# A change to a kernel

A Trainium2 kernel in raw Bass. Each change is traced through the code before it is run; then its result is given, and at the end why.

## The inputs

From the reference program:

~~~python
kernel_name = 'mk_prb_d1_jaxref_r8_51bd08'
~~~

The reference program's inputs, by name, type and shape:

~~~text
L0_attn_x: float32 [16, 256, 128]
L0_attn_W_q: float32 [128, 128]
L0_attn_W_k: float32 [128, 128]
L0_attn_W_v: float32 [128, 128]
L0_attn_W_o: float32 [128, 128]
L0_attn_gn_weight: float32 [128]
L0_attn_gn_bias: float32 [128]
L0_ffn_norm_w: float32 [128]
L0_ffn_w_macro: float32 [4, 128]
L0_ffn_w_micro: float32 [4, 2, 128]
L0_ffn_w1: float32 [8, 256, 128]
L0_ffn_w2: float32 [8, 128, 256]
~~~

## The kernel

This version passes the check below. Parts that the changes do not touch are left out, as marked.

~~~python
from contextlib import ExitStack
import concourse.bass as bass
from concourse import mybir
F32 = mybir.dt.float32
F32R = mybir.dt.float32r
ALU = mybir.AluOpType
ACT = mybir.ActivationFunctionType
AX_X = mybir.AxisListType.X
P = 128
B, T, D = 16, 256, 128
H = 16
DH = D // H
GH = 4
G = H // GH
TB = T // P
ITEM = 512
TI = ITEM // P
NI = B * T // ITEM
SLOTS = 2 * NI
E = 8
NG, PG = 4, 2
F = 256
FC = F // P
K = E * FC
LAG = 3
RING = 4
NR = NG + E
# ... lines 28 to 35 stand in the diff
                  ("qdecay", GH * T), ("kdecay", T), ("kdecay_tok", P), ("qdecay_plain", P),
                  ("headmask", P), ("causal", P), ("headmean", P)):
    CONST[_name] = (_at, _at + _w)
# ... lines 39 to 46 stand in the diff
GN_OPS = 10
def constants():
    import numpy as np
    c = np.zeros((P, NCONST), np.float32)
    def put(name, a):
        lo, hi = CONST[name]
        c[:, lo:hi] = np.asarray(a, np.float64).reshape(a.shape[0], -1)
# ... lines 54 to 56 left out
    t = np.arange(T)[None, :]
# ... lines 58 to 62 left out
    put("kdecay_tok", (g ** -np.arange(P)[None, :]).T)
# ... lines 64 to 67 left out
    put("qdecay_plain", q[:, P:T])
    put("earlier", np.tile((np.arange(NG)[:, None] > np.arange(NG)[None, :]).astype(float)[None], (P, 1, 1)))
    put("wins_needed", np.tile(np.arange(NG)[None] - 1.0, (P, 1)))
    put("minus_half", np.full((P, 8), -0.5))
# ... lines 72 to 77 stand in the diff
    eng.wait_ge(sem, value)
def program(nc, x, w_q, w_k, w_v, w_o, gn_weight, gn_bias, norm_w, w_macro, w_micro, w1, w2, const, out):
    z_dram = nc.dram_tensor("z_rounds", (2 * NI * ITEM, D), F32, kind="Internal").ap()
    xa_dram = nc.dram_tensor("x_plus_attn", (B * T, D), F32, kind="Internal").ap()
    c_dram = nc.dram_tensor("combine", (SLOTS * E * TI, P), F32, kind="Internal").ap()
    x_rows = x.rearrange("b t d -> (b t) d")
    out_rows = out.rearrange("b t d -> (b t) d")
    def item_rows(rows, i):
        return rows[bass.ds(i * ITEM, ITEM), :].rearrange("(t p) d -> p t d", p=P)
    def batch_rows(rows, b):
        return rows[bass.ds(b * T, T), :].rearrange("(t p) d -> p t d", p=P)
    with ExitStack() as ctx:
        def sb(name, shape, dt=F32):
            return ctx.enter_context(nc.sbuf_tensor(name, shape, dt))
        def bank(name):
            return ctx.enter_context(nc.psum_tensor(name, [P, 512], F32))
        def sem(name):
            return ctx.enter_context(nc.semaphore(name))
        cst = sb("cst", [P, NCONST])
        def const_of(name):
            return cst[:, CONST[name][0]:CONST[name][1]]
        ident = const_of("ident")
        vecs = sb("vecs", [P, 3])
# ... lines 101 to 106 stand in the diff
        w1hi = sb("w1hi", [P, K, P], F32R)
# ... lines 108 to 121 stand in the diff
        rstd = sb("rstd", [P, TI])
        zhi = sb("zhi", [P, 2, ITEM], F32R)
        zlo = sb("zlo", [P, 2, ITEM], F32R)
        lgT = sb("lgT", [P, ITEM])
        logit = sb("logit", [P, TI, NR])
        rt = sb("rt", [P, 24, TI * NG])
        beats = sb("beats", [P, 3, TI, NG, NG])
        combine = sb("combine_tok", [P, NG, PG, TI])
        combine_T = sb("combine_T", [E * TI, P])
        cbc = sb("cbc", [P, 2, E, ITEM])
        hf = sb("hf", [P, RING, ITEM])
# ... lines 133 to 139 left out
        xt = sb("xt", [P, TB, D])
# ... lines 141 to 155 left out
        ynT = sb("ynT", [P, T])
        xa_out = sb("xa_out", [P, TB, D])
        up = [bank(f"up{n}") for n in range(2)]
        down = [bank(f"down{n}") for n in range(2)]
        m0, m1, pp, yy = bank("m0"), bank("m1"), bank("pp"), bank("yy")
        wbank = up + down
# ... lines 162 to 179 stand in the diff
        s_whi = sem("s_whi")
        s_wlo = sem("s_wlo")
        s_ln = sem("s_ln")
        s_ln_step = sem("s_ln_step")
        s_ln_var = sem("s_ln_var")
        s_ln_pow = sem("s_ln_pow")
# ... lines 186 to 225 left out
        s_gn_ms = sem("s_gn_ms")
        s_gn_pow = sem("s_gn_pow")
        s_yn = sem("s_yn")
# ... lines 229 to 237 stand in the diff
                slot(it * 2 + 1, 1, second=True)
                slot(it * 2 + 2, 0, second=True)
            for i in range(SLOTS - 1 - 2 * pairs_alone, SLOTS - 1):
                slot(i, i % 2, second=True)
            slot(SLOTS - 1, 1, second=True, last=True)
# ... lines 243 to 278 stand in the diff
                    sp.wait_ge(s_xa_stored, (i - NI) * 32 + 32)
                    sp.dma_start(xa_in[:], item_rows(xa_dram, i - NI)).then_inc(s_xa_in, 16)
            def finish_store(i, second):
                if second:
                    sp.wait_ge(s_fin_out, at(i - NI, 1, 1))
                else:
                    sp.wait_ge(s_fin_sum, at(i, 1, 1))
                dst = item_rows(out_rows, i - NI) if second else item_rows(z_dram, i + NI)
                sp.dma_start(dst, res[:]).then_inc(s_z_stored, 16)
# ... lines 288 to 294 stand in the diff
                    sp.wait_ge(s_xT, at(i, 1, 1))
                    if first:
                        sp.wait_ge(s_z_stored, 16)
                    sp.dma_start(xt[:], batch_rows(z_dram, i + 1)).then_inc(s_xt, 16)
# ... lines 299 to 318 stand in the diff
        def _(pe):
            pe.wait_ge(s_const0, 16)
            def weights(n):
# ... lines 322 to 340 stand in the diff
                pe.wait_ge(s_zn, at(j, 1, 1))
                wait(pe, s_cT_sb, at(j, 1, 0))
                for t in range(TI):
                    mm = pe.transpose(pp[:, t * P:(t + 1) * P], zn[:, t, :], ident)
                mm.then_inc(s_zT, 1)
            def prep_logits(j, par):
                pe.wait_ge(s_zlo, at(j, 1, 1))
                pe.matmul(pp[:, :], rhi[:], zhi[:, par, :], start=True, stop=False)
                pe.matmul(pp[:, :], rlo[:], zhi[:, par, :], start=False, stop=False)
                pe.matmul(pp[:, :], rhi[:], zlo[:, par, :], start=False, stop=True).then_inc(s_lgT, 1)
            def prep_logits_back(j):
                pe.wait_ge(s_lgT_sb, at(j, 1, 1))
                for t in range(TI):
                    mm = pe.transpose(pp[:, t * P:(t + 1) * P], lgT[:, t * P:(t + 1) * P], ident)
                mm.then_inc(s_logit, 1)
            def prep_combine(j):
                pe.wait_ge(s_router, at(j, ROUTER_OPS, ROUTER_OPS))
                pe.transpose(pp[0:E * TI, 0:P], combine[:].rearrange("p g k t -> p (g k t)"), ident)\
                    .then_inc(s_cT, 1)
            def expert_up(i, par, k):
                if k == 0:
                    pe.wait_ge(s_zlo, at(i, 1, 1))
                wait(pe, s_hhi, at(i, K, k - 1))
# ... lines 364 to 366 left out
                pe.matmul(o, w1hi[:, k, :], zlo[:, par, :], start=False, stop=True).then_inc(s_up, 1)
            def expert_down(i, k):
                e, first = k // FC, k % FC == 0
                pe.wait_ge(s_hlo, at(i, K, k + 1))
                if first:
                    wait(pe, s_prod, at(i, E, e - 1))
# ... lines 373 to 375 left out
                pe.matmul(o, w2hi[:, k, :], hlo[:, k % RING, :], start=False, stop=not first)\
                    .then_inc(s_down, 1)
            def finish(i, par):
                pe.wait_ge(s_acc, at(i, E - 1, E - 1))
                pe.wait_ge(s_logit_sb, min(i + 3, SLOTS) if isinstance(i, int) else at(i, 1, 3))
                for t in range(TI):
                    mm = pe.transpose(pp[:, t * P:(t + 1) * P], acc[:, par, t * P:(t + 1) * P], ident)
                mm.then_inc(s_fin, 1)
            def ret_transpose(i):
                if isinstance(i, int) and i == 0:
                    pe.wait_ge(s_ln, 1)
# ... lines 387 to 393 stand in the diff
            def ret_qk(i):
                pe.wait_ge(s_xT_sb, at(i, 1, 1))
                pe.matmul(m1[:, 0:T], wT[:, 0, :], xT[:], start=True, stop=True)
                pe.matmul(m1[:, T:2 * T], wT[:, 1, :], xT[:], start=True, stop=True).then_inc(s_qk, 1)
            def ret_vk(i):
                for t in range(TB):
                    mm = pe.matmul(m0[:, t * T:(t + 1) * T], xT[:, t * P:(t + 1) * P],
                                   wT[:, 1:3, :].rearrange("p a n -> p (a n)"), start=True, stop=True)
                mm.then_inc(s_vk, 1)
# ... lines 403 to 407 left out
            def ret_score(i, t, g):
# ... lines 409 to 414 left out
                rows = slice(32 * g, 32 * g + 32)
                pe.matmul(o[:, :], kT[rows, t * P:(t + 1) * P], qblk[rows, :, t * P:(t + 1) * P],
                          start=True, stop=True, tile_position=(32 * g, 0)).then_inc(s_score, 1)
            def ret_av(i, t):
                pe.wait_ge(s_A, at(i, TB * G, (t + 1) * G))
                o = yy[:, t * P:(t + 1) * P]
                if t == 0:
                    wait(pe, s_wo_sb, at(i, 1, 0))
                else:
                    pe.matmul(o, state[:], q1[:], start=True, stop=False, skip_group_check=True)
                for h in range(GH):
                    for g in range(G):
                        mm = pe.matmul(yy[32 * g:32 * g + 32, t * P:(t + 1) * P],
# ... lines 428 to 430 left out
                mm.then_inc(s_av, 1)
            def ret_head_mean(i):
                pe.wait_ge(s_gn, at(i, GN_OPS, 6))
                pe.matmul(yy[:, T:T + 2], const_of("headmean"), ghm[:], start=True, stop=True)\
                    .then_inc(s_gn_ps, 1)
            def ret_out(i):
                pe.wait_ge(s_yn, at(i, 1, 1))
                for t in range(TB):
# ... lines 439 to 460 stand in the diff
                        expert_down(i, k - LAG)
                    elif not first:
                        expert_down(i - 1, k - LAG + K)
                    if k == 0:
                        ret_transpose(i)
                    if k == 1:
                        ret_qk(i)
                    if k == 2:
                        ret_vk(i)
                    if k == 1 and not first:
                        ret_head_mean(i - 1)
                    if k == 4:
# ... lines 473 to 478 stand in the diff
                        if k == 5:
                            prep_logits(i + 1, 1 - par)
                        if k == 6:
                            prep_logits_back(i + 1)
                    if k == 9 and not first:
                        finish(i - 1, 1 - par)
                    if 5 <= k < 5 + TB * G:
                        ret_score(i, (k - 5) // G, (k - 5) % G)
                    if k == 10:
                        ret_av(i, 0)
                    if k == 14:
                        ret_av(i, 1)
                    if k == 13 and not last:
                        if not first:
                            pe.wait_ge(s_fin_sum, at(i, 1, 0))
                        prep_combine(i + 1)
            slots_of(pe, slot)
            for k in range(K - LAG, K):
                expert_down(SLOTS - 1, k)
            ret_head_mean(B - 1)
            ret_out(B - 1)
# ... lines 500 to 523 stand in the diff
                act.wait_ge(s_zT, at(j, 1, 1))
                wait(act, s_up, at(j, K, -K))
                act.activation(zhi[:, par, :], pp[:, :], ACT.Copy, scale=norm_col).then_inc(s_zhi, 1)
# ... lines 527 to 529 left out
            def router_tanh(j):
                act.wait_ge(s_router, at(j, ROUTER_OPS, 5))
                act.activation(rt[:, 6, :], rt[:, 5, :], ACT.Tanh, scale=0.5).then_inc(s_tanh, 1)
                act.activation(rt[:, 7, :], rt[:, 3, :], ACT.Abs).then_inc(s_tanh, 1)
                act.wait_ge(s_tanh, at(j, 3, 2))
                act.activation(rt[:, 8, :], rt[:, 7, :], ACT.Tanh, scale=0.5).then_inc(s_tanh, 1)
            def prep_combine(j):
                act.wait_ge(s_cT, at(j, 1, 1))
                wait(act, s_c_stored, at(j, 16, 0))
                act.activation(combine_T[:], pp[0:E * TI, 0:P], ACT.Copy).then_inc(s_cT_sb, 1)
            def hidden(i, k):
                act.wait_ge(s_up, at(i, K, k + 1))
                wait(act, s_hlo, at(i, K, k + 1 - RING))
                act.activation(hf[:, k % RING, :], up[k % 2][:, :], ACT.Silu).then_inc(s_hf, 1)
                wait(act, s_down, at(i, K, k + 1 - RING))
                act.activation(hhi[:, k % RING, :], up[k % 2][:, :], ACT.Silu).then_inc(s_hhi, 1)
            def ret_xT(i):
                act.wait_ge(s_xT, at(i, 1, 1))
                wait(act, s_vk, at(i, 1, 0))
                act.activation(xT[:], m0[:, 0:T], ACT.Copy).then_inc(s_xT_sb, 1)
            def ret_v(i):
                act.wait_ge(s_vk, at(i, 1, 1))
                wait(act, s_av, at(i, TB, 0))
                for t in range(TB):
                    src = m0[:, t * T + P:(t + 1) * T].rearrange("p (g h d) -> p g h d", g=G, h=GH)
                    flat = vpad[:, t].rearrange("p g h a d -> p g (h a) d")[:, :, ::GH + 1, :]
                    act.activation(flat, src, ACT.Copy).then_inc(s_v_sb, 1)
                act.activation(v0[:], m0[:, P:T], ACT.Copy).then_inc(s_v_sb, 1)
            def ret_norm(i):
                act.wait_ge(s_gn, at(i, GN_OPS, GN_OPS))
# ... lines 560 to 580 stand in the diff
                        ret_xT(i)
                    if k == 2:
# ... lines 583 to 588 stand in the diff
                        if k == 5:
                            prep_logits(i + 1)
                        if k == 8:
                            router_tanh(i + 1)
                        if k == 13:
                            prep_combine(i + 1)
            slots_of(act, slot)
# ... lines 596 to 635 stand in the diff
            dve.memset(rlo[:].bitcast(F32), 0.0).then_inc(s_zero, 1)
            dve.memset(vpad[:].rearrange("p t g h a d -> p (t g h a d)"), 0.0).then_inc(s_zero, 1)
            def prep_mean_square(j):
# ... lines 639 to 641 left out
                dve.tensor_scalar(ms[:, 1, :], ms[:, 0, :], 1.0 / D, RMS_EPS, ALU.mult, ALU.add)\
                    .then_inc(s_ms, 1)
            def prep_low(j, par):
                dve.wait_ge(s_zhi, at(j, 1, 1))
                dve.scalar_tensor_tensor(out=zlo[:, par, :], in0=pp[:, :], scalar=norm_col,
# ... lines 647 to 658 left out
            def router(j, part):
                m = logit[:, :, 0:NG]
                u = logit[:, :, NG:NR].rearrange("p t (g k) -> p t g k", k=PG)
                def need(n):
                    dve.wait_ge(s_router, at(j, ROUTER_OPS, n))
                if part == 0:
# ... lines 665 to 674 left out
                    dve.tensor_tensor(row(5), m, wide(one(0)), ALU.subtract).then_inc(s_router, 1)
# ... lines 676 to 678 left out
                    dve.tensor_tensor(beats[:, 1], beats[:, 0], early, ALU.mult).then_inc(s_router, 1)
                if part == 1:
                    need(6)
                    dve.tensor_tensor(beats[:, 2], beats[:, 1], beats[:, 1].rearrange("p t i j -> p t j i"),
                                      ALU.subtract).then_inc(s_router, 1)
# ... lines 684 to 704 left out
                if part == 3:
                    need(14)
                    dve.tensor_tensor(row(16), row(15), row(10), ALU.mult).then_inc(s_router, 1)
# ... lines 708 to 710 left out
                    dve.tensor_tensor(row(21), row(16), row(12), ALU.mult).then_inc(s_router, 1)
                    need(17)
                    dve.scalar_tensor_tensor(out=one(19), in0=one(17), scalar=TOPK_EPS, in1=one(18),
                                             op0=ALU.mult, op1=ALU.add).then_inc(s_router, 1)
                if part == 4:
                    need(19)
                    dve.tensor_tensor(row(20), row(14), wide(one(19)), ALU.mult).then_inc(s_router, 1)
# ... lines 718 to 720 left out
                    dve.tensor_tensor(row(23), row(21), row(22), ALU.mult).then_inc(s_router, 1)
                    need(22)
                    wait(dve, s_cT, at(j, 1, 0))
                    picked = combine[:].rearrange("p g k t -> p k t g")
                    dve.tensor_tensor(picked[:, 0], row(23), row(4), ALU.mult).then_inc(s_router, 1)
                    need(23)
                    dve.tensor_tensor(picked[:, 1], row(23), picked[:, 0], ALU.subtract)\
                        .then_inc(s_router, 1)
            def low(i, k):
                dve.wait_ge(s_hhi, at(i, K, k + 1))
                wait(dve, s_down, at(i, K, k + 1 - RING))
                dve.tensor_tensor(hlo[:, k % RING, :], hf[:, k % RING, :],
# ... lines 733 to 740 stand in the diff
                    dst = prod[:, e % 2, :]
                dve.tensor_tensor(dst, down[e % 2][:, :], cbc[:, par, e, :], ALU.mult).then_inc(s_prod, 1)
# ... lines 743 to 749 stand in the diff
                if second:
                    dve.wait_ge(s_fin_sum, at(i, 1, 1))
                    dve.wait_ge(s_xa_in, at(i - NI, 16, 16))
                    dve.tensor_tensor(flat, flat, xa_in[:].rearrange("p t d -> p (t d)"), ALU.add)\
                        .then_inc(s_fin_out, 1)
            def ret_qk(i):
                dve.wait_ge(s_qk, at(i, 1, 1))
                wait(dve, s_av, at(i, TB, 0))
                dve.tensor_tensor(qblk[:], m1[:, 0:T].unsqueeze(1).broadcast_to([P, GH, T]),
                                  const_of("qdecay").rearrange("p (h t) -> p h t", h=GH), ALU.mult)\
                    .then_inc(s_qk_sb, 1)
                dve.tensor_tensor(q1[:], m1[:, P:T], const_of("qdecay_plain"), ALU.mult).then_inc(s_qk_sb, 1)
                dve.tensor_tensor(kT[:], m1[:, T:2 * T], const_of("kdecay"), ALU.mult).then_inc(s_qk_sb, 1)
            def ret_k0(i):
                dve.wait_ge(s_v_sb, at(i, V_COPIES, V_COPIES))
                dve.tensor_tensor(k0[:], m0[:, 0:P], const_of("kdecay_tok"), ALU.mult).then_inc(s_k0, 1)
# ... lines 766 to 769 left out
            def ret_mask(i, n):
                dve.wait_ge(s_score, at(i, TB * G, n + 1))
                t, g = n // G, n % G
                src = (m0, m1)[g % 2][:, :].rearrange("p (h q) -> p h q", h=GH)
                dve.tensor_tensor(A[:, t, g], src, const_of("causal").unsqueeze(1).broadcast_to([P, GH, P]),
                                  ALU.mult).then_inc(s_A, 1)
            def ret_stats(i):
                dve.wait_ge(s_av, at(i, TB, TB))
                dve.bn_stats(gst[:], yy[:, 0:T]).then_inc(s_gn, 1)
                dve.wait_ge(s_gn, at(i, GN_OPS, 1))
                me, ve, mo, vo = gst[:, 1:2], gst[:, 2:3], gst[:, 4:5], gst[:, 5:6]
                dve.tensor_scalar(ghm[:, 0:1], me, mo, 0.5, ALU.add, ALU.mult).then_inc(s_gn, 1)
                dve.tensor_tensor(gsq[:, 0:1], me, me, ALU.mult).then_inc(s_gn, 1)
                dve.tensor_scalar(gsq[:, 1:2], ve, vo, 1.0 / T, ALU.add, ALU.mult).then_inc(s_gn, 1)
                dve.wait_ge(s_gn, at(i, GN_OPS, 3))
                dve.scalar_tensor_tensor(out=gsq[:, 2:3], in0=mo, scalar=mo, in1=gsq[:, 0:1],
                                         op0=ALU.mult, op1=ALU.add).then_inc(s_gn, 1)
                dve.wait_ge(s_gn, at(i, GN_OPS, 5))
                dve.scalar_tensor_tensor(out=ghm[:, 1:2], in0=gsq[:, 2:3], scalar=0.5, in1=gsq[:, 1:2],
                                         op0=ALU.mult, op1=ALU.add).then_inc(s_gn, 1)
            def ret_var(i):
                dve.wait_ge(s_gn_ps, at(i, 1, 1))
                dve.tensor_copy(gmv[:], yy[:, T:T + 2]).then_inc(s_gn_mean, 1)
                dve.wait_ge(s_gn_mean, at(i, 1, 1))
                dve.tensor_tensor(gv[:, 0:1], gmv[:, 0:1], gmv[:, 0:1], ALU.mult).then_inc(s_gn, 1)
                dve.wait_ge(s_gn, at(i, GN_OPS, 7))
                dve.scalar_tensor_tensor(out=gv[:, 1:2], in0=gmv[:, 1:2], scalar=LN_EPS, in1=gv[:, 0:1],
                                         op0=ALU.add, op1=ALU.subtract).then_inc(s_gn, 1)
            def ret_affine(i):
                dve.wait_ge(s_gn_pow, at(i, 1, 1))
                dve.tensor_tensor(gv[:, 2:3], gst[:, 0:1], gnw_col, ALU.mult).then_inc(s_gn, 1)
                dve.wait_ge(s_gn, at(i, GN_OPS, 9))
                dve.tensor_tensor(gst[:, 1:2], gmv[:, 0:1], gv[:, 2:3], ALU.mult).then_inc(s_gn_ms, 1)
                dve.wait_ge(s_gn_ms, at(i, 1, 1))
                dve.tensor_tensor(gv[:, 3:4], gnb_col, gst[:, 1:2], ALU.subtract).then_inc(s_gn, 1)
            def ret_residual(i):
                dve.wait_ge(s_wo, at(i, 1, 1))
                dve.wait_ge(s_xres, at(i, 16, 16))
# ... lines 808 to 835 stand in the diff
                        if k >= 4:
                            weigh(i, par, (k - 4) // 2)
                        elif not first:
                            weigh(i - 1, 1 - par, E - 2 + k // 2)
                    if k == 0 and not last:
                        prep_mean_square(i + 1)
                    if k == 1:
                        ret_qk(i)
                    if k == 2 and not first:
                        ret_var(i - 1)
                    if k == 4 and not first:
                        ret_affine(i - 1)
                    if k == 2:
                        ret_k0(i)
                    if k == 4:
                        ret_state(i)
                    if k == 3 and not last:
                        prep_low(i + 1, 1 - par)
                    if k == 7 and not first:
                        ret_residual(i - 1)
                    if 5 <= k < 5 + TB * G:
                        ret_mask(i, k - 5)
                    if not last:
                        if k == 6:
                            prep_logits(i + 1)
                        if 7 <= k < 12:
# ... lines 862 to 869 stand in the diff
            ret_affine(B - 1)
            weigh(SLOTS - 1, 1, E - 2)
            weigh(SLOTS - 1, 1, E - 1)
            ret_residual(B - 1)
            finish(SLOTS - 1, True)
        @block.gpsimd
        def _(pool):
# ... lines 877 to 888 stand in the diff
                else:
                    pool.wait_ge(s_zt, at(j - 2, 16, 16))
                wait(pool, s_zT, at(j, 1, 0))
                pool.tensor_tensor(zn[:], source(j)[:], source(j)[:], ALU.mult).then_inc(s_sq, 1)
            def prep_norm(j):
                pool.wait_ge(s_ms, at(j, 2, 2))
                pool.tensor_tensor(rstd[:], ms[:, 1, :], half[:, 0:TI], ALU.pow).then_inc(s_rstd, 1)
                pool.wait_ge(s_rstd, at(j, 1, 1))
                pool.tensor_tensor(zn[:], source(j)[:], rstd[:].unsqueeze(2).broadcast_to([P, TI, D]), ALU.mult)\
                    .then_inc(s_zn, 1)
            def add(i, par, e):
                pool.wait_ge(s_prod, at(i, E, e + 1))
                if e > 1:
                    pool.wait_ge(s_acc, at(i, E - 1, e - 1))
                pool.tensor_tensor(acc[:, par, :], acc[:, par, :], prod[:, e % 2, :], ALU.add)\
                    .then_inc(s_acc, 1)
# ... lines 905 to 916 stand in the diff
                    add(i - 1, 1 - par, E - 2)
                if not last:
                    prep_norm(i + 1)
                if not first:
                    group_norm(i - 1)
# ... lines 922 to 929 stand in the diff
            add(SLOTS - 1, 1, E - 2)
            add(SLOTS - 1, 1, E - 1)
_INS = ["L0_attn_x", "L0_attn_W_q", "L0_attn_W_k", "L0_attn_W_v", "L0_attn_W_o", "L0_attn_gn_weight",
# ... lines 933 to 950 left out
~~~

## The check

Each version is built for the chip and then run in the instruction-level simulator with its race detector on. The run must end, and the outputs must be finite and agree with the reference within bounds. A version can fail by a data race, a semaphore race, a deadlock, NaN or inf, wrong values, a read of memory that it has not written, or a refusal by the build. The simulator fills memory that was never written with NaN and refuses most reads of bytes that still belong to an earlier tile. The race detector takes semaphore waits and drains, with what follows from them, as order. Queue order serves between TensorE's matmuls and transposes, except in the row-tile case below; on another engine it does not order a compute instruction's write after an earlier compute instruction's read, whatever the distance. It also counts as data races, when nothing orders them, two engines on one PSUM bank and 32-partition quadrant, reads included; two matmuls from different row tiles of one tiling mode into one bank and quadrant; and two Pool instructions in which different Q7 cores both read or both write the same 16 partitions, the cores being counted from each operand's start partition. A wait on an engine's compute instruction covers its earlier compute instructions. Most reads of SBUF or PSUM bytes last written under another tensor's name are refused, padding included.

## Change 1, to the kernel above

~~~diff
--- before.py
+++ after.py
@@ -28,8 +28,7 @@
 LN_EPS = 1e-5
 RMS_EPS = 1e-6
 TOPK_EPS = 1e-9
-LNC = NI
-LNT = B * T // P // LNC
+LNBUF = 4
 CONST = {}
 _at = 0
 for _name, _w in (("ident", P), ("earlier", NG * NG), ("wins_needed", NG), ("minus_half", 8),
@@ -39,8 +38,10 @@
     _at += _w
 NCONST = _at
 NFIRST = CONST["qdecay"][0]
+WPROJ = 1 + K // 4
 WGROUPS = 2 + 2 * K // 4
-LN_BEFORE = 3
+LN_OPS = TI + 6
+CBC_PARTS = 4
 ROUTER_OPS = 24
 V_COPIES = 3
 QK_OPS = 3
@@ -72,6 +73,8 @@
     return c
 def at(i, per_slot, nth):
     return i * per_slot + nth
+def block_of(n):
+    return (n - 1 if n < WPROJ else n - WPROJ - 1) * 4
 def wait(eng, sem, value):
     if isinstance(value, int) and value <= 0:
         return
@@ -101,6 +104,7 @@
         norm_col, gnw_col, gnb_col = (vecs[:, n:n + 1] for n in range(3))
         wnat = sb("wnat", [P, 4, D])
         rnat = sb("rnat", [NR, D])
+        spare = sb("spare", [P, 1])
         wT = sb("wT", [P, 4, D])
         rhi = sb("rhi", [P, P], F32R)
         rlo = sb("rlo", [P, P], F32R)
@@ -108,14 +112,14 @@
         w1lo = sb("w1lo", [P, K, P], F32R)
         w2hi = sb("w2hi", [P, K, P], F32R)
         w2lo = sb("w2lo", [P, K, P], F32R)
-        xall = sb("xall", [P, LNC, LNT, D])
+        xln = sb("xln", [P, LNBUF, TI, D])
         w1nat = sb("w1nat", [P, K, D])
         w2nat_sb = sb("w2nat", [P, E, F])
         w2nat = w2nat_sb[:]
         def w2nat_block(c):
             return w2nat_sb[:, c // FC, (c % FC) * P:(c % FC + 1) * P]
-        stats = sb("stats", [P, LNC, LNT, 6])
-        ln = sb("ln", [P, LNC, 6, LNT])
+        stats = sb("stats", [P, TI, 6])
+        ln = sb("ln", [P, 6, TI])
         zt = sb("zt", [P, TI, D])
         zn = sb("zn", [P, TI, D])
         ms = sb("ms", [P, 2, TI])
@@ -162,18 +166,21 @@
         s_const0 = sem("s_const0")
         s_const = sem("s_const")
         s_vecs = sem("s_vecs")
+        s_vecs2 = sem("s_vecs2")
         s_wnat = sem("s_wnat")
         s_rnat = sem("s_rnat")
         s_w1nat = sem("s_w1nat")
         s_w2nat = sem("s_w2nat")
-        s_xall = [sem(f"s_xall{n}") for n in range(LNC)]
+        s_xln = sem("s_xln")
         s_zt = sem("s_zt")
         s_xt = sem("s_xt")
         s_xres = sem("s_xres")
         s_base = sem("s_base")
         s_xa_in = sem("s_xa_in")
         s_cbc = sem("s_cbc")
+        s_cbc_first = [sem(f"s_cbc_first{n}") for n in range(CBC_PARTS)]
         s_z_stored = sem("s_z_stored")
+        s_piece_stored = sem("s_piece_stored")
         s_xa_stored = sem("s_xa_stored")
         s_c_stored = sem("s_c_stored")
         s_wtp = sem("s_wtp")
@@ -229,9 +236,14 @@
         s_wo = sem("s_wo")
         s_wo_sb = sem("s_wo_sb")
         s_zero = sem("s_zero")
+        def buf_of(c, par):
+            return xln[:, c] if isinstance(c, int) else xln[:, 1 - par]
         def slots_of(eng, slot, pairs_alone=0):
             slot(0, 0, first=True)
-            with eng.Fori(0, NI // 2) as it:
+            with eng.Fori(0, NI // 4) as it:
+                slot(it * 2 + 1, 1, norm=True)
+                slot(it * 2 + 2, 0, norm=True)
+            with eng.Fori(NI // 4, NI // 2) as it:
                 slot(it * 2 + 1, 1)
                 slot(it * 2 + 2, 0)
             with eng.Fori(NI // 2, NI - 1 - pairs_alone) as it:
@@ -243,36 +255,41 @@
         block = ctx.enter_context(nc.Block())
         @block.sync
         def _(sp):
-            x_pieces = x_rows.rearrange("(c t p) d -> c p t d", c=LNC, p=P)
-            z_pieces = z_dram[0:B * T, :].rearrange("(c t p) d -> c p t d", c=LNC, p=P)
-            sp.dma_start(xall[:, 0], x_pieces[0]).then_inc(s_xall[0], 16)
+            def load_piece(c, par):
+                sp.dma_start(buf_of(c, par), item_rows(x_rows, c)).then_inc(s_xln, 16)
+            def store_piece(c, par):
+                sp.wait_ge(s_ln, at(c, 1, 1))
+                stored = s_z_stored if isinstance(c, int) and c == 0 else s_piece_stored
+                sp.dma_start(item_rows(z_dram, c), buf_of(c, par)).then_inc(stored, 16)
+            load_piece(0, 0)
             sp.dma_start(cst[:, 0:NFIRST], const[:, 0:NFIRST]).then_inc(s_const0, 16)
             for n, w in enumerate((w_q, w_k, w_v, w_o)):
                 sp.dma_start(wnat[:, n, :], w).then_inc(s_wnat, 16)
-            sp.dma_start(xall[:, 1], x_pieces[1]).then_inc(s_xall[1], 16)
+            sp.wait_ge(s_xln, 16)
+            load_piece(1, 0)
             sp.dma_start(cst[:, NFIRST:], const[:, NFIRST:]).then_inc(s_const, 16)
-            for n in range(2, LNC):
-                sp.dma_start(xall[:, n], x_pieces[n]).then_inc(s_xall[n], 16)
+            for c in (2, 3):
+                sp.wait_ge(s_xln, at(c, 16, 0))
+                load_piece(c, 0)
             sp.dma_start(xres[:], batch_rows(x_rows, 0)).then_inc(s_xres, 16)
-            def store_piece(n):
-                sp.wait_ge(s_ln, n + 1)
-                sp.dma_start(z_pieces[n], xall[:, n]).then_inc(s_z_stored, 16)
-            store_piece(0)
-            def load_item(j, stored):
+            store_piece(0, 0)
+            def load_item(j):
                 sp.wait_ge(s_zn, at(j, 1, 0))
-                sp.wait_ge(s_z_stored, stored * 16)
                 sp.dma_start(zt[:], item_rows(z_dram, j)).then_inc(s_zt, 16)
-            def spread(j, par, prods):
+            def spread(j, par, prods, signals):
                 sp.wait_ge(s_cT_sb, at(j, 1, 1))
                 rows = c_dram[bass.ds(j * (E * TI), E * TI), :]
                 sp.dma_start(rows, combine_T[:]).then_inc(s_c_stored, 16)
                 wait(sp, s_prod, prods)
-                sp.wait_ge(s_c_stored, at(j, 16, 16))
-                flat = rows.rearrange("(o r) p -> o (r p)", o=1).broadcast_to([P, E * ITEM])
-                sp.dma_start(cbc[:, par].rearrange("p e t -> p (e t)"), flat).then_inc(s_cbc, 16)
-            spread(0, 0, 0)
-            for n in range(1, LN_BEFORE):
-                store_piece(n)
+                sp.wait_ge(s_c_stored, (j + 1) * 16)
+                flat = rows.rearrange("(o r) p -> o (r p)", o=1)
+                dst = cbc[:, par].rearrange("p e t -> p (e t)")
+                step = E * ITEM // len(signals)
+                for n, signal in enumerate(signals):
+                    cols = slice(n * step, (n + 1) * step)
+                    sp.dma_start(dst[:, cols], flat[:, cols].broadcast_to([P, step])).then_inc(signal, 16)
+            spread(0, 0, 0, s_cbc_first)
+            store_piece(1, 0)
             def finish_loads(i, second):
                 sp.dma_start(base[:], item_rows(z_dram, i)).then_inc(s_base, 16)
                 if second:
@@ -288,7 +305,11 @@
             def store_retention(b):
                 sp.wait_ge(s_wo_sb, at(b, 1, 1))
                 sp.dma_start(batch_rows(xa_dram, b), xa_out[:]).then_inc(s_xa_stored, 16)
-            def slot(i, par, first=False, second=False, last=False):
+            def slot(i, par, first=False, norm=False, second=False, last=False):
+                if norm:
+                    c = i + 3
+                    sp.wait_ge(s_piece_stored, at(c, 16, -32))
+                    load_piece(c, par)
                 if not first:
                     finish_loads(i - 1, second)
                 if not last:
@@ -299,20 +320,33 @@
                 if not first:
                     store_retention(i - 1)
                     sp.dma_start(xres[:], batch_rows(x_rows, i)).then_inc(s_xres, 16)
-                if not last and not (isinstance(i, int) and i == SLOTS - 2):
-                    load_item(i + 2, LN_BEFORE if first else LNC + i - 1)
                 if first:
-                    for n in range(LN_BEFORE, LNC):
-                        store_piece(n)
-                else:
+                    store_piece(2, 0)
+                    sp.wait_ge(s_piece_stored, 32)
+                    load_item(2)
+                elif norm:
+                    j = i + 2
+                    sp.wait_ge(s_piece_stored, at(j, 16, 0))
+                    load_item(j)
+                elif not last and not (isinstance(i, int) and i == SLOTS - 2):
+                    j = i + 2
+                    sp.wait_ge(s_piece_stored, 16 * (NI - 1))
+                    sp.wait_ge(s_z_stored, at(j, 16, -32))
+                    load_item(j)
+                if not first:
                     finish_store(i - 1, second)
+                if first:
+                    store_piece(3, 0)
                 if not last:
-                    spread(i + 1, 1 - par, at(i, E, 0))
+                    spread(i + 1, 1 - par, at(i, E, 0), [s_cbc])
+                if norm:
+                    store_piece(i + 3, par)
             slots_of(sp, slot, pairs_alone=1)
             store_retention(B - 1)
             finish_loads(SLOTS - 1, True)
             finish_store(SLOTS - 1, True)
-            sp.wait_ge(s_z_stored, 16 * (LNC + SLOTS))
+            sp.wait_ge(s_z_stored, 16 * (1 + SLOTS))
+            sp.wait_ge(s_piece_stored, 16 * (NI - 1))
             sp.wait_ge(s_xa_stored, 16 * B)
             sp.wait_ge(s_c_stored, 16 * SLOTS)
         @block.tensor
@@ -322,19 +356,19 @@
                 o = wbank[n % 4]
                 if n >= 4:
                     pe.wait_ge(s_whi, n - 3)
-                    wait(pe, s_wlo, n - 4)
+                    pe.wait_ge(s_wlo, n - 3)
                 if n == 0:
+                    pe.wait_ge(s_rnat, 32)
+                    mm = pe.transpose(o[:, 0:NR], rnat[:, :], ident[0:NR, 0:NR])
+                elif n == WPROJ:
                     pe.wait_ge(s_wnat, 64)
                     for m in range(4):
                         mm = pe.transpose(o[:, m * P:(m + 1) * P], wnat[:, m, :], ident)
-                elif n == 1:
-                    pe.wait_ge(s_rnat, 32)
-                    mm = pe.transpose(o[:, 0:NR], rnat[:, :], ident[0:NR, 0:NR])
                 else:
-                    pe.wait_ge(s_w1nat if n < 2 + K // 4 else s_w2nat, 16)
+                    pe.wait_ge(s_w1nat if n < WPROJ else s_w2nat, 16)
                     for m in range(4):
-                        c = (n - 2) * 4 + m
-                        src = w1nat[:, c, :] if c < K else w2nat_block(c - K)
+                        c = block_of(n) + m
+                        src = w1nat[:, c, :] if n < WPROJ else w2nat_block(c)
                         mm = pe.transpose(o[:, m * P:(m + 1) * P], src, ident)
                 mm.then_inc(s_wtp, 1)
             def prep_transpose(j, par):
@@ -387,7 +421,7 @@
                 else:
                     pe.wait_ge(s_xt, at(i - 1, 16, 16))
                 wait(pe, s_A, at(i, TB * G, 0))
-                src = xall[:, 0] if isinstance(i, int) and i == 0 else xt
+                src = xln[:, 0] if isinstance(i, int) and i == 0 else xt
                 for t in range(TB):
                     mm = pe.transpose(m0[:, t * P:(t + 1) * P], src[:, t, :], ident)
                 mm.then_inc(s_xT, 1)
@@ -439,22 +473,18 @@
                     mm = pe.matmul(yy[:, T + t * P:T + (t + 1) * P], ynT[:, t * P:(t + 1) * P], wT[:, 3, :],
                                    start=True, stop=True)
                 mm.then_inc(s_wo, 1)
-            for n in range(4):
+            for n in range(WPROJ):
                 weights(n)
             prep_transpose(0, 0)
-            weights(4)
-            weights(5)
             prep_logits(0, 0)
-            weights(6)
-            weights(7)
+            weights(WPROJ)
             prep_logits_back(0)
-            weights(8)
-            weights(9)
-            prep_combine(0)
+            for n in range(WPROJ + 1, WGROUPS):
+                weights(n)
             pe.wait_ge(s_whi, WGROUPS)
-            pe.wait_ge(s_wlo, WGROUPS - 1)
+            pe.wait_ge(s_wlo, WGROUPS)
             pe.wait_ge(s_const, 16)
-            def slot(i, par, first=False, second=False, last=False):
+            def slot(i, par, first=False, norm=False, second=False, last=False):
                 for k in range(K):
                     expert_up(i, par, k)
                     if k >= LAG:
@@ -473,6 +503,8 @@
                         ret_state(i)
                     if k == 6 and not first:
                         ret_out(i - 1)
+                    if k == 2 and first:
+                        prep_combine(0)
                     if not last:
                         if k == 3:
                             prep_transpose(i + 1, 1 - par)
@@ -500,24 +532,23 @@
             finish(SLOTS - 1, 1)
         @block.scalar
         def _(act):
+            act.dma_start(w1nat[:], w1.rearrange("e (c p) d -> p (e c) d", p=P)).then_inc(s_w1nat, 16)
             act.dma_start(rnat[0:NG, :], w_macro).then_inc(s_rnat, 16)
             act.dma_start(rnat[NG:NR, :], w_micro.rearrange("g e d -> (g e) d")).then_inc(s_rnat, 16)
             act.dma_start(vecs[:, 0:1], norm_w.rearrange("(p o) -> p o", o=1)).then_inc(s_vecs, 16)
-            act.dma_start(vecs[:, 1:2], gn_weight.rearrange("(p o) -> p o", o=1)).then_inc(s_vecs, 16)
-            act.dma_start(vecs[:, 2:3], gn_bias.rearrange("(p o) -> p o", o=1)).then_inc(s_vecs, 16)
-            act.dma_start(w1nat[:], w1.rearrange("e (c p) d -> p (e c) d", p=P)).then_inc(s_w1nat, 16)
             act.dma_start(w2nat, w2.rearrange("e d f -> d e f")).then_inc(s_w2nat, 16)
+            act.dma_start(vecs[:, 1:2], gn_weight.rearrange("(p o) -> p o", o=1)).then_inc(s_vecs2, 16)
+            act.dma_start(vecs[:, 2:3], gn_bias.rearrange("(p o) -> p o", o=1)).then_inc(s_vecs2, 16)
             def weights(n):
                 act.wait_ge(s_wtp, n + 1)
                 if n == 0:
-                    dst, src = wT[:].rearrange("p a n -> p (a n)"), wbank[0][:, :]
-                elif n == 1:
                     act.wait_ge(s_zero, 2)
-                    dst, src = rhi[:, 0:NR], wbank[1][:, 0:NR]
+                    dst, src = rhi[:, 0:NR], wbank[0][:, 0:NR]
+                elif n == WPROJ:
+                    dst, src = wT[:].rearrange("p a n -> p (a n)"), wbank[n % 4][:, :]
                 else:
-                    c = (n - 2) * 4
-                    dst = (w1hi[:, c:c + 4, :] if c < K else w2hi[:, c - K:c - K + 4, :])\
-                        .rearrange("p a n -> p (a n)")
+                    c = block_of(n)
+                    dst = (w1hi if n < WPROJ else w2hi)[:, c:c + 4, :].rearrange("p a n -> p (a n)")
                     src = wbank[n % 4][:, :]
                 act.activation(dst, src, ACT.Copy).then_inc(s_whi, 1)
             def prep_high(j, par):
@@ -560,21 +591,18 @@
                 wait(act, s_wo, at(i, 1, 0))
                 act.activation(ynT[:], yy[:, 0:T], ACT.Identity, scale=gv[:, 2:3], bias=gv[:, 3:4])\
                     .then_inc(s_yn, 1)
-            for n in range(4):
+            for n in range(WPROJ):
                 weights(n)
-            act.wait_ge(s_vecs, 48)
+            act.wait_ge(s_vecs, 16)
             prep_high(0, 0)
-            weights(4)
-            weights(5)
             prep_logits(0)
-            weights(6)
-            weights(7)
-            router_tanh(0)
-            weights(8)
-            weights(9)
-            prep_combine(0)
+            weights(WPROJ)
+            for n in range(WPROJ + 1, WGROUPS):
+                weights(n)
+                if n == WPROJ + 1:
+                    router_tanh(0)
             act.wait_ge(s_zero, 3)
-            def slot(i, par, first=False, second=False, last=False):
+            def slot(i, par, first=False, norm=False, second=False, last=False):
                 for k in range(K):
                     hidden(i, k)
                     if k == 0:
@@ -583,6 +611,8 @@
                         ret_v(i)
                     if k == 4 and not first:
                         ret_norm(i - 1)
+                    if k == 2 and first:
+                        prep_combine(0)
                     if not last:
                         if k == 3:
                             prep_high(i + 1, 1 - par)
@@ -596,40 +626,44 @@
             ret_norm(B - 1)
         @block.vector
         def _(dve):
-            ops = LNT + 6
-            def layernorm(c):
+            def layernorm_stats(c, par):
                 def need(n):
-                    dve.wait_ge(s_ln_step, at(c, ops, n))
-                dve.wait_ge(s_xall[c], 16)
-                for t in range(LNT):
-                    dve.bn_stats(stats[:, c, t, :], xall[:, c, t, :]).then_inc(s_ln_step, 1)
-                me, ve, mo, vo = (stats[:, c, :, f] for f in (1, 2, 4, 5))
-                mean2, diff, v2, sq, var, mean = (ln[:, c, f, :] for f in range(6))
-                need(LNT)
+                    dve.wait_ge(s_ln_step, at(c, LN_OPS, n))
+                x = buf_of(c, par)
+                dve.wait_ge(s_xln, at(c, 16, 16))
+                for t in range(TI):
+                    dve.bn_stats(stats[:, t, :], x[:, t, :]).then_inc(s_ln_step, 1)
+                me, ve, mo, vo = (stats[:, :, f] for f in (1, 2, 4, 5))
+                mean2, diff, v2, sq, var, mean = (ln[:, f, :] for f in range(6))
+                need(TI)
                 dve.tensor_tensor(diff, me, mo, ALU.subtract).then_inc(s_ln_step, 1)
                 dve.tensor_tensor(v2, ve, vo, ALU.add).then_inc(s_ln_step, 1)
                 dve.tensor_tensor(mean2, me, mo, ALU.add).then_inc(s_ln_step, 1)
-                need(LNT + 2)
+                need(TI + 2)
                 dve.tensor_tensor(sq, diff, diff, ALU.mult).then_inc(s_ln_step, 1)
                 dve.tensor_scalar(v2, v2, 1.0 / D, LN_EPS, ALU.mult, ALU.add).then_inc(s_ln_step, 1)
-                need(LNT + 5)
+                need(TI + 5)
                 dve.scalar_tensor_tensor(out=var, in0=sq, scalar=0.25, in1=v2, op0=ALU.mult, op1=ALU.add)\
                     .then_inc(s_ln_var, 1)
                 dve.tensor_scalar(mean, mean2, 0.5, None, ALU.mult).then_inc(s_ln_step, 1)
-                need(LNT + 6)
-                dve.wait_ge(s_ln_pow, c + 1)
-                for t in range(LNT):
-                    last = dve.tensor_scalar(xall[:, c, t, :], xall[:, c, t, :], ln[:, c, 5, t:t + 1],
-                                             ln[:, c, 0, t:t + 1], ALU.subtract, ALU.mult)
+            def layernorm_apply(c, par):
+                x = buf_of(c, par)
+                dve.wait_ge(s_ln_step, at(c, LN_OPS, LN_OPS))
+                dve.wait_ge(s_ln_pow, at(c, 1, 1))
+                for t in range(TI):
+                    last = dve.tensor_scalar(x[:, t, :], x[:, t, :], ln[:, 5, t:t + 1],
+                                             ln[:, 0, t:t + 1], ALU.subtract, ALU.mult)
                 last.then_inc(s_ln, 1)
             def weights(n):
                 dve.wait_ge(s_whi, n + 1)
-                c = (n - 2) * 4
-                if n == 1:
-                    dst, src, hi = rlo[:, 0:NR], wbank[1][:, 0:NR], rhi[:, 0:NR]
+                if n == WPROJ:
+                    dst, src, hi = spare[:, 0:1], wbank[n % 4][:, 0:1], wT[:, 0, 0:1]
+                elif n == 0:
+                    dst, src, hi = rlo[:, 0:NR], wbank[0][:, 0:NR], rhi[:, 0:NR]
                 else:
-                    his, los = (w1hi, w1lo) if c < K else (w2hi, w2lo)
-                    dst, hi = (a[:, c % K:c % K + 4, :].rearrange("p a n -> p (a n)") for a in (los, his))
+                    c = block_of(n)
+                    his, los = (w1hi, w1lo) if n < WPROJ else (w2hi, w2lo)
+                    dst, hi = (a[:, c:c + 4, :].rearrange("p a n -> p (a n)") for a in (los, his))
                     src = wbank[n % 4][:, :]
                 dve.tensor_tensor(dst, src, hi.bitcast(F32), ALU.subtract).then_inc(s_wlo, 1)
             dve.memset(rhi[:].bitcast(F32), 0.0).then_inc(s_zero, 1)
@@ -733,8 +767,12 @@
                                   hhi[:, k % RING, :].bitcast(F32), ALU.subtract).then_inc(s_hlo, 1)
             def weigh(i, par, e):
                 dve.wait_ge(s_down, at(i, K, FC * (e + 1)))
+                if isinstance(i, int) and i == 0:
+                    if e * CBC_PARTS % E == 0:
+                        dve.wait_ge(s_cbc_first[e * CBC_PARTS // E], 16)
+                elif e == 0:
+                    dve.wait_ge(s_cbc, at(i, 16, 0))
                 if e == 0:
-                    dve.wait_ge(s_cbc, at(i, 16, 16))
                     dst = acc[:, par, :]
                 else:
                     wait(dve, s_acc, at(i, E - 1, e - 2) if e >= 2 else at(i, E - 1, 0))
@@ -743,7 +781,7 @@
             def finish(i, second):
                 dve.wait_ge(s_fin, at(i, 1, 1))
                 dve.wait_ge(s_base, at(i, 16, 16))
-                dve.wait_ge(s_z_stored, (i + LNC) * 16)
+                dve.wait_ge(s_z_stored, at(i, 16, 16))
                 flat = res[:].rearrange("p t d -> p (t d)")
                 dve.tensor_tensor(flat, pp[:, :], base[:].rearrange("p t d -> p (t d)"), ALU.add)\
                     .then_inc(s_fin_sum, 1)
@@ -808,28 +846,29 @@
                 wait(dve, s_xa_stored, at(i, 16, 0))
                 dve.tensor_tensor(xa_out[:].rearrange("p t d -> p (t d)"), yy[:, T:2 * T],
                                   xres[:].rearrange("p t d -> p (t d)"), ALU.add).then_inc(s_wo_sb, 1)
-            layernorm(0)
+            layernorm_stats(0, 0)
+            layernorm_apply(0, 0)
             prep_mean_square(0)
             dve.wait_ge(s_zero, 3)
-            for n in range(1, 4):
+            for n in range(WPROJ):
                 weights(n)
-            dve.wait_ge(s_vecs, 48)
+            dve.wait_ge(s_vecs, 16)
             prep_low(0, 0)
-            weights(4)
-            weights(5)
-            layernorm(1)
+            weights(WPROJ)
+            layernorm_stats(1, 0)
             prep_logits(0)
             router(0, 0)
-            weights(6)
+            weights(WPROJ + 1)
             router(0, 1)
-            weights(7)
+            weights(WPROJ + 2)
             router(0, 2)
-            weights(8)
+            weights(WPROJ + 3)
             router(0, 3)
-            weights(9)
             router(0, 4)
-            layernorm(2)
-            def slot(i, par, first=False, second=False, last=False):
+            weights(WPROJ + 4)
+            layernorm_apply(1, 0)
+            dve.wait_ge(s_vecs2, 32)
+            def slot(i, par, first=False, norm=False, second=False, last=False):
                 for k in range(K):
                     low(i, k)
                     if k % 2 == 0:
@@ -862,8 +901,16 @@
                             router(i + 1, k - 7)
                     if k == 9 and not first:
                         finish(i - 1, second)
-                    if first and k >= 4 and k % 2 == 1 and LN_BEFORE + (k - 5) // 2 < LNC:
-                        layernorm(LN_BEFORE + (k - 5) // 2)
+                    if first and k == 5:
+                        layernorm_stats(2, par)
+                    if first and k == 7:
+                        layernorm_apply(2, par)
+                    if (first or norm) and k == 9:
+                        layernorm_stats(3 if first else i + 3, par)
+                    if (first or norm) and k == 12:
+                        layernorm_apply(3 if first else i + 3, par)
+                if first:
+                    dve.wait_ge(s_cbc_first[-1], 16)
                 ret_stats(i)
             slots_of(dve, slot)
             ret_var(B - 1)
@@ -877,12 +924,11 @@
             half = const_of("minus_half")
             pool.wait_ge(s_const0, 16)
             def layernorm(c):
-                pool.wait_ge(s_ln_var, c + 1)
-                pool.wait_ge(s_ln_step, at(c, LNT + 6, LNT + 6))
-                pool.tensor_tensor(ln[:, c, 0, :], ln[:, c, 4, :], half[:, 0:LNT], ALU.pow)\
-                    .then_inc(s_ln_pow, 1)
+                pool.wait_ge(s_ln_var, at(c, 1, 1))
+                pool.wait_ge(s_ln_step, at(c, LN_OPS, LN_OPS))
+                pool.tensor_tensor(ln[:, 0, :], ln[:, 4, :], half[:, 0:TI], ALU.pow).then_inc(s_ln_pow, 1)
             def source(j):
-                return xall[:, j] if isinstance(j, int) and j < 2 else zt
+                return xln[:, j] if isinstance(j, int) and j < 2 else zt
             def prep_square(j):
                 if isinstance(j, int) and j < 2:
                     pool.wait_ge(s_ln, j + 1)
@@ -905,12 +951,11 @@
             layernorm(0)
             prep_square(0)
             prep_norm(0)
-            for c in range(1, LN_BEFORE):
-                layernorm(c)
+            layernorm(1)
             def group_norm(b):
                 pool.wait_ge(s_gn, at(b, GN_OPS, 8))
                 pool.tensor_tensor(gst[:, 0:1], gv[:, 1:2], half[:, 0:1], ALU.pow).then_inc(s_gn_pow, 1)
-            def slot(i, par, first=False, second=False, last=False):
+            def slot(i, par, first=False, norm=False, second=False, last=False):
                 if not last:
                     prep_square(i + 1)
                 if not first:
@@ -922,8 +967,10 @@
                 if not first:
                     add(i - 1, 1 - par, E - 1)
                 for e in range(1, E - 2):
-                    if first:
-                        layernorm(LN_BEFORE + e - 1)
+                    if first and e == 1:
+                        layernorm(2)
+                    if (first or norm) and e == 3:
+                        layernorm(3 if first else i + 3)
                     add(i, par, e)
             slots_of(pool, slot)
             group_norm(B - 1)
~~~

### Trace

Step 1, the diff in order.
- Constants: LNC/LNT go; LNBUF=4, WPROJ=1+16//4=5, LN_OPS=4+6=10, CBC_PARTS=4; `block_of` added.
- SBUF: `spare` added; `xall` (8 pieces) becomes `xln` (4); `stats` and `ln` become single.
- Semaphores: s_vecs2, s_xln, s_cbc_first[4], s_piece_stored added; s_xall removed.
- `slots_of`: norm slots i=1..4, plain 5..8.
- SP: piece loads and stores become streamed; `load_item` waits change; `spread` takes a signal list.
- PE, ACT: weight order is router, w1, projections, w2; prep_combine(0) moves to slot 0, k=2.
- DVE: layernorm is split into stats and apply; `weigh` and `finish` waits change.
- Pool: layernorm of 2, 3 and i+3 sits inside the slots.

Step 2, weights and banks. Groups run 0..9, bank n%4. Group 5 now also increments s_wlo, by writing `spare` from `wbank[n % 4][:, 0:1]`, so s_wlo counts n+1 and `pe.wait_ge(s_wlo, n - 3)` is exact: group 5 in bank 1 waits for 2, which means DVE has finished group 1. DVE reads a bank only after `dve.wait_ge(s_whi, n + 1)`, so ACT and DVE never share one. DVE calls 0..4, 5, 6, 7, 8, 9, all ten. `spare` is written before any read and nobody reads it; wT has been written once s_whi is 6.

Step 3, can the preamble lock? PE groups 0..4, then prep_transpose(0), which needs s_zn=1 from Pool, which needs DVE layernorm 0; DVE does that before any weights. ACT prep_high(0) needs s_zT; DVE prep_low(0) needs s_zhi; PE prep_logits(0) needs s_zlo. ACT does group 5 after prep_logits(0); PE issues group 5 before prep_logits_back(0), needing whi and wlo at 2 and s_wnat at 64. DVE group 5 waits for whi 6, which ACT gives. ACT does group 6 and then router_tanh(0), waiting for router count 5; DVE runs router(0,0) before its group 6. PE group 9 needs wlo 6, already given. The chain advances.

Step 4, vecs. norm_col needs only `s_vecs` 16. gn columns are read by DVE in ret_affine, after `dve.wait_ge(s_vecs2, 32)`. The printed ret_norm on ACT reads gv, not vecs. Closed.

Step 5, single `stats` and `ln`: does a write pass an earlier DVE read? The count per piece is 4 bn_stats +3 +2 +1 = 10 = LN_OPS. New bn_stats follow the previous apply, which waited for `at(c, LN_OPS, LN_OPS)`, past all readers of stats. The first writes into `ln` come after `need(TI)`, a wait on the new piece's bn_stats; these stand on DVE's queue behind the old apply, and such a wait covers earlier instructions, so the reads of ln 0 and 5 are done. Pool's read of ln 4 is covered by `s_ln_pow`, waited for in apply. Pool's write of ln 0 follows s_ln_step 10, past the `mean` op that reads it.

Step 6, the xln buffers. c=0..3 use their own. In norm slots i=1,2,3,4, c=4,5,6,7 go to `1 - par` = 0,1,0,1, the same on SP and DVE.
- c=4 overwrites piece 0: its store is waited for by `sp.wait_ge(s_z_stored, 16)` in slot 0, PE's transpose of `xln[:, 0]` by `s_xT`, Pool's reads by s_zn≥2 in load_item(2).
- c=5 waits for s_piece_stored 48, so pieces 1, 2 and 3 are stored.
- c=6 waits for 64, which includes piece 4; c=7 waits for 80, which includes 5.

Step 7, can a store fill another's count? Slot 0 issues store 2, then waits for 32 (1 and 2) before store 3. Slot i waits for `at(j, 16, 0)`, 16(i+2), before store i+3 is issued, so one store at most is in flight past each waited value. The Trainium skill warns that two DMAs in flight on one semaphore can pass a wait early; here no wait needs a count which a later store could fill. Loads on s_xln: 1, 2 and 3 each wait for the previous load; c=4 follows store 3, which waited for s_ln 4 and so for load 3. Each later c has the same link through store c-1.

Step 8, reads of z_dram. load_item(2) follows 32, load_item(3) 48, load_item(6) in slot 4 follows 96. From slot 5: 112, all seven pieces, plus s_z_stored 16j-32 = 16i. Before slot i's load_item, increments issued are piece 0 and finish_store 0..i-2, which is i of them, so the wait is reachable. In slot 6, j=8, it waits for 96, covering finish_store(0). xt of batch i+1 needs piece (i+1)//2: batch 2 in slot 1 needs piece 1, waited for in slot 0. finish_loads(i-1) needs piece i-1: 3 in slot 4 was awaited in slot 1. DVE finish(i) waits for 16(i+1): piece 0 and stores 0..i-1. The final counts of 16·17 and 16·7 agree.

Step 9, the combine moved to slot 0. PE at k=2 writes pp after router count 24, so DVE's earlier pp reads are done; ACT copies at k=2 after s_cT. PE's prep_transpose(1) at k=3 waits for `s_cT_sb` 1 before writing pp again. SP is held in spread(0) until then, but the first later SP work needed is cbc, at DVE k=4. DVE's next `combine` write waits for s_cT 1.

Step 10, cbc. Parts have 8·512/4 = 1024 columns, two experts. Slot 0 waits for parts at e=0, 2, 4; is e=6 missed, since slot 1 calls weigh with a symbolic i? `dve.wait_ge(s_cbc_first[-1], 16)` at slot 0's end covers it. Later items: s_cbc gets i increments by item i, and `at(i, 16, 0)` matches. Spread i+1 needs router i+1, run by DVE at k=7..11, after weigh(i,0) at k=4 has already passed its wait; no counts mix.

Step 11, slot deadlock. Slot 0: stats(2) k=5, Pool layernorm(2) before add 1, apply k=7; weigh e=3 at k=10 needs add 1. stats(3) k=9, Pool layernorm(3) after add 2, which needs weigh e=2 at k=8; apply is at k=12, where weigh e=4 needs add 2 only. SP store 2 needs k=7, store 3 k=12, spread(1) k=13. In norm slots the load is issued first, stats come at k=9, finish_store after k=9, spread k=13, store after k=12. No cycle.

Step 12, space: xall's 16 KiB per partition becomes 8 KiB, stats and ln shrink, `spare` is tiny.

Step 13, weighing. No fault found. The riskiest new access is the reload of buffer 0 by c=4, closed by `sp.wait_ge(s_z_stored, 16)` with s_xT and s_zn; next is the single `ln`, closed by `need(TI)`. Hidden router lines are unchanged. The version should pass.

Verdict before the run: it passes the check (chance of passing: 88 in 100).

### Result

The version passed the check.

## Why change 1 passed

A near version failed with a semaphore race:

~~~text
SemaphoreRace: DVE (I-4383) waits for semaphore $114 s_cbc >= 16, which can be met by SP (I-71) (incremented it to 16) and also by SP (I-74) (incremented it to 64): on hardware the wait may pass after either.
~~~

From that version to this one (the hunks that bear on the fault; one other is left out):

~~~diff
--- before.py
+++ after.py
@@ -179,4 +179,5 @@
         s_xa_in = sem("s_xa_in")
         s_cbc = sem("s_cbc")
+        s_cbc_first = [sem(f"s_cbc_first{n}") for n in range(CBC_PARTS)]
         s_z_stored = sem("s_z_stored")
         s_piece_stored = sem("s_piece_stored")
@@ -276,17 +277,17 @@
                 sp.wait_ge(s_zn, at(j, 1, 0))
                 sp.dma_start(zt[:], item_rows(z_dram, j)).then_inc(s_zt, 16)
-            def spread(j, par, prods, parts=1):
+            def spread(j, par, prods, signals):
                 sp.wait_ge(s_cT_sb, at(j, 1, 1))
                 rows = c_dram[bass.ds(j * (E * TI), E * TI), :]
                 sp.dma_start(rows, combine_T[:]).then_inc(s_c_stored, 16)
                 wait(sp, s_prod, prods)
-                sp.wait_ge(s_c_stored, at(j, 16, 16))
+                sp.wait_ge(s_c_stored, (j + 1) * 16)
                 flat = rows.rearrange("(o r) p -> o (r p)", o=1)
                 dst = cbc[:, par].rearrange("p e t -> p (e t)")
-                step = E * ITEM // parts
-                for n in range(parts):
+                step = E * ITEM // len(signals)
+                for n, signal in enumerate(signals):
                     cols = slice(n * step, (n + 1) * step)
-                    sp.dma_start(dst[:, cols], flat[:, cols].broadcast_to([P, step])).then_inc(s_cbc, 16)
-            spread(0, 0, 0, CBC_PARTS)
+                    sp.dma_start(dst[:, cols], flat[:, cols].broadcast_to([P, step])).then_inc(signal, 16)
+            spread(0, 0, 0, s_cbc_first)
             store_piece(1, 0)
             def finish_loads(i, second):
@@ -337,5 +339,5 @@
                     store_piece(3, 0)
                 if not last:
-                    spread(i + 1, 1 - par, at(i, E, 0))
+                    spread(i + 1, 1 - par, at(i, E, 0), [s_cbc])
                 if norm:
                     store_piece(i + 3, par)
@@ -767,7 +769,8 @@
                 dve.wait_ge(s_down, at(i, K, FC * (e + 1)))
                 if isinstance(i, int) and i == 0:
-                    dve.wait_ge(s_cbc, 16 * (e * CBC_PARTS // E + 1))
+                    if e * CBC_PARTS % E == 0:
+                        dve.wait_ge(s_cbc_first[e * CBC_PARTS // E], 16)
                 elif e == 0:
-                    dve.wait_ge(s_cbc, at(i, 16, 16 * CBC_PARTS))
+                    dve.wait_ge(s_cbc, at(i, 16, 0))
                 if e == 0:
                     dst = acc[:, par, :]
@@ -907,4 +910,6 @@
                     if (first or norm) and k == 12:
                         layernorm_apply(3 if first else i + 3, par)
+                if first:
+                    dve.wait_ge(s_cbc_first[-1], 16)
                 ret_stats(i)
             slots_of(dve, slot)
~~~

The weakest place is the first combine broadcast. `spread(0, 0, 0, s_cbc_first)` issues four DMAs of 1024 columns (two experts each) with no wait between them, and DVE starts on the first part while the others may be in flight. It holds because `for n, signal in enumerate(signals):` gives each part its own semaphore. `dve.wait_ge(s_cbc_first[e * CBC_PARTS // E], 16)` at e=0, 2, 4 can then be met by one DMA only. The last part is used in slot 1, where `i` is symbolic, so `dve.wait_ge(s_cbc_first[-1], 16)` closes slot 0.

In the near version all four parts incremented `s_cbc`, and DVE waited for 16, then 32 and so on. The message shows `s_cbc >= 16` being met by I-71 (to 16) or I-74 (to 64), likely the first and last part. The deciding rule is in the message, and the Trainium skill's page on DMA agrees: DMAs in flight together finish in no fixed order, and their partial increments can fill a shared count, hence one semaphore per in-flight slot. Later items issue one `s_cbc` DMA each, so `at(i, 16, 0)` is exact: 16 for item 1. How the near version would fare on a chip was not run; that page measured stale reads in this pattern.

The trace in hindsight. The forecast was right. Step 10 decided it: 8·512/4 = 1024 columns, waits at e=0, 2, 4, the e=6 case closed at slot 0's end, and 16i on `s_cbc` for later items. It did not spell out that a single semaphore over the four parts would race, and step 13 ranked the `xln` reload as riskiest instead. Step 7 applied that very rule, but to piece stores and loads. Recounted: LN_OPS 10, s_wlo 2 and 6, s_piece_stored 48, 64, 80, 96 and 112, s_z_stored 16i, final 16·17 and 16·7 all hold. The pass settles, for the simulator, the doubts over buffer reuse, single `ln` and the moved combine. Step 13's remark on hidden router lines rested on left-out code.

To carry over. When one DMA is split into parts that are consumed separately, check that parts in flight together do not share a semaphore with intermediate waits. Check also that every part, including one consumed in a later loop body, is waited for.
